# A change to a kernel

A Trainium2 kernel in raw Bass. Each change is traced through the code before it is run; then its result is given, and at the end why.

## The inputs

From the reference program:

~~~python
kernel_name = 'mk_adj_resnorm_d2_adj_r2_bc81e4'
_drawn_inputs = setup_inputs
def setup_inputs(seed: int=0):
    np.random.seed(seed)
    _w = jnp.asarray
    def _rec_inputs():
        import jax
        import jax.numpy as jnp
        _gk = jax.random.key(seed)
        x = -0.0005207 + 1.001 * jax.random.normal(jax.random.fold_in(_gk, 1), (8192, 128), jnp.float32)
        _a = jax.random.bernoulli(jax.random.fold_in(_gk, 2), 0.00195312, (8192, 8192))
        _a = jnp.logical_or(_a, jnp.swapaxes(_a, -1, -2))
        _a = jnp.logical_or(_a, jnp.eye(8192, dtype=bool))
        adj = _a.astype(jnp.int32)
        return (x, adj)
    x, adj = _rec_inputs()
    def _L0_gnn_setup():
        import jax, jax.numpy as jnp
        import numpy as np
        N = 4096
        D_IN = 128
        D_OUT = 128
        NEG_INF = -9000000000000000.0
        key = jax.random.key(seed)
        k1, k2, k3, k4 = jax.random.split(key, 4)
        node_features = jax.random.normal(k1, (N, D_IN), dtype=jnp.float32)
        adjacency_matrix = jax.random.randint(k2, (N, N), 0, 2, dtype=jnp.int32)
        W = jax.random.normal(k3, (D_OUT, D_IN), dtype=jnp.float32) / np.sqrt(D_IN)
        b_W = jnp.zeros((D_OUT,), dtype=jnp.float32)
        a_vec = jax.random.normal(k4, (2 * D_OUT,), dtype=jnp.float32) / np.sqrt(2 * D_OUT)
        b_a = jnp.zeros((1,), dtype=jnp.float32)
        return {'node_features': node_features, 'adjacency_matrix': adjacency_matrix, 'W': W, 'b_W': b_W, 'a_vec': a_vec, 'b_a': b_a}
    _L0_gnn_all = _L0_gnn_setup()
    _L0_gnn_in = {k: v for k, v in _L0_gnn_all.items() if k in ('W', 'b_W', 'a_vec', 'b_a')}
    del _L0_gnn_all
    def _L1_gnn_setup():
        import jax, jax.numpy as jnp
        import numpy as np
        N, IN_DIM, OUT_DIM = (4096, 128, 128)
        NEG_INF = -1000000000.0
        key = jax.random.key(seed)
        k1, k2, k3, k4 = jax.random.split(key, 4)
        X = jax.random.normal(k1, (N, IN_DIM), dtype=jnp.float32)
        A = jax.random.randint(k2, (N, N), 0, 2).astype(jnp.int32)
        W_fc = jax.random.normal(k3, (IN_DIM, OUT_DIM), dtype=jnp.float32) * (1.0 / np.sqrt(IN_DIM))
        b_fc = jnp.zeros((OUT_DIM,), dtype=jnp.float32)
        w_att = jax.random.normal(k4, (2 * OUT_DIM,), dtype=jnp.float32) * (1.0 / np.sqrt(2 * OUT_DIM))
        b_att = jnp.zeros((), dtype=jnp.float32)
        return {'X': X, 'A': A, 'W_fc': W_fc, 'b_fc': b_fc, 'w_att': w_att, 'b_att': b_att}
    _L1_gnn_all = _L1_gnn_setup()
    _L1_gnn_in = {k: v for k, v in _L1_gnn_all.items() if k in ('W_fc', 'b_fc', 'w_att', 'b_att')}
    del _L1_gnn_all
    return {'x': x, 'adj': adj, 'L0_gnn_W': _L0_gnn_in['W'], 'L0_gnn_b_W': _L0_gnn_in['b_W'], 'L0_gnn_a_vec': _L0_gnn_in['a_vec'], 'L0_gnn_b_a': _L0_gnn_in['b_a'], 'L1_gnn_W_fc': _L1_gnn_in['W_fc'], 'L1_gnn_b_fc': _L1_gnn_in['b_fc'], 'L1_gnn_w_att': _L1_gnn_in['w_att'], 'L1_gnn_b_att': _L1_gnn_in['b_att']}
def setup_inputs(seed=0):
    import zlib
    import numpy as np
    out = dict(_drawn_inputs(seed))
    spreads = {'L0_gnn_b_W': (0.0, 0.1), 'L1_gnn_b_fc': (0.0, 0.1)}
    factors = {}
    for name, (base, spread) in spreads.items():
        noise = np.random.default_rng([zlib.crc32(name.encode()), seed]).standard_normal(out[name].shape)
        drawn = base * np.exp(spread * noise) if base else spread * noise
        out[name] = jnp.asarray(drawn.astype(out[name].dtype))
    for name, factor in factors.items():
        out[name] = (out[name] * factor).astype(out[name].dtype)
    return out
~~~

## The kernel

This version passes the check below. Parts that the changes do not touch are left out, as marked.

~~~python
def build_two_layer_gat(nc, x, adj, w0, w0t, b0_col, b0, a12, ba, w1, b1, watt, packer, eye, out):
    import concourse.bass as bass
    from concourse import mybir
    from contextlib import ExitStack
    dt = mybir.dt
    F32, F16, F8 = dt.float32, dt.float16, dt.float8e4
    FLAG = dt.float8e3
    U8, U16, U32, I8, I32 = dt.uint8, dt.uint16, dt.uint32, dt.int8, dt.int32
    ALU, ACT, AX = mybir.AluOpType, mybir.ActivationFunctionType, mybir.AxisListType
    MAX = bass.bass_isa.ReduceOp.max
    ds = bass.ds
    P = 128
    N, D = x.shape
    TILES = N // P
    QUARTERS = 4
    CH = N // QUARTERS
    JQ = CH // P
    JH = TILES // 2
    QK = CH // (2 * P)
    WCOLS = CH // 2
    HALF = D + 1
    COLS = 2 * HALF
# ... lines 23 to 25 left out
    GJ = 8
    NG = TILES // GJ
    SLOPE = 0.2
    EPS = 1e-5
    LO = 2.0 ** 11
    TOP = 2.0 ** 25
    MASK = 0x4040
# ... lines 33 to 39 stand in the diff
    x_tiles = x.rearrange("(k p e) d -> e k p d", p=P, e=2)
    out_tiles = out.rearrange("(k p e) d -> e k p d", p=P, e=2)
    words_dram = nc.dram_tensor("words_dram", (TILES, P, WCOLS), U16, kind="Internal").ap()
    xh_dram = nc.dram_tensor("xh_dram", (TILES, P, 2 * D), F32, kind="Internal").ap()
    def row(dram, t):
        return dram[ds(t, 1)].rearrange("o p d -> p (o d)")
# ... lines 46 to 48 left out
    with ctx:
        def sb(name, shape, dtype):
            return ctx.enter_context(nc.sbuf_tensor(name, shape, dtype))
        def pb(name, shape, dtype):
            return ctx.enter_context(nc.psum_tensor(name, shape, dtype))
        def sem(name):
            return ctx.enter_context(nc.semaphore(name))
        s2_row = sb("s2_row", [P, N], F32)
        wts_pos = sb("wts_pos", [P, TILES, COLS], F16)
        wts_neg = sb("wts_neg", [P, TILES, COLS], F16)
        adj_in = sb("adj_in", [P, QUARTERS, CH], I32)
        h1_all = adj_in[:, :, :].rearrange("p q c -> p (q c)").bitcast(F32).rearrange("p (t d) -> p t d", d=D)
        present = sb("present", [P, QUARTERS, CH], U8)
        words_in = present[:, :, :].rearrange("p q c -> p (q c)").bitcast(U16).rearrange(
            "p (s w) -> p s w", w=WCOLS)
        edges = sb("edges", [P, QUARTERS, CH], U8)
        codes = sb("codes", [P, 2, CH], U8)
        words = sb("words", [P, 2, QK, P], U16)
# ... lines 67 to 73 left out
        XBUFS = 4
        acc = sb("acc", [P, 2, 2 * COLS], F32)
        early = NG // 2
        under_masks = masks[:, 1].rearrange("p a k i -> p (a k i)").bitcast(F32)
        slots_pos = [scratch[:, n % 2, :] for n in range(NG)]
        low_wts = wts_pos[:, :, :].rearrange("p t c -> p (t c)").bitcast(F32)
        slots_neg = [under_masks[:, n * GJ * D:(n + 1) * GJ * D] for n in range(early)] + [
# ... lines 81 to 88 stand in the diff
        num = scratch[:, 0, 6 * D:6 * D + HALF]
        guarded = sb("guarded", [P, HALF], F32)
        pre = scratch[:, 0, 4 * D:6 * D].rearrange("p (b d) -> p b d", b=2)
        w0_sb = sb("w0_sb", [P, D], F32)
        h_rhs = sb("h_rhs", [P, D + 2], F32)
        b0_row = sb("b0_row", [P, D], F32)
        w1_sb = sb("w1_sb", [P, D], F32)
        eye_sb = sb("eye_sb", [P, P], F32)
        rep = sb("rep", [P, P], F32)
        x1T_sb = rep
        ones = w0_sb
        b1_row = sb("b1_row", [P, D], F32)
        wdst_row = sb("wdst_row", [P, D], F32)
        mean_row = sb("mean_row", [P, HALF], F32)
        hsum = h_rhs[:, 0:D]
        a12_sb = sb("a12_sb", [P, 2], F32)
        b0_sb = sb("b0_sb", [P, 1], F32)
        dn = sb("dn", [P, 2, TILES, 2], F16)
        ba_sb = sb("ba_sb", [P, 1], F32)
        s12 = sb("s12", [P, TILES, 2], F32)
        s_dst = sb("s_dst", [P, TILES], F32)
# ... lines 110 to 114 left out
        beta = sb("beta", [P, TILES], F32)
        v = sb("v", [P, 2, TILES], F32)
# ... lines 117 to 123 stand in the diff
        minus_half = sb("minus_half", [P, 1], F32)
        iszero = sb("iszero", [P, 1], F32)
        rden = sb("rden", [P, 2], F32)
# ... lines 127 to 129 left out
        rstd = sb("rstd", [P, 2], F32)
        psum = pb("psum", [P, 8, 512], F32)
# ... lines 132 to 137 stand in the diff
        const_in, eye_in, later_in = sem("const_in"), sem("eye_in"), sem("later_in")
        x_in_landed = [sem(f"x_in_landed{k}") for k in range(XSLOTS)]
        small_done, h_rhs_ready = sem("small_done"), sem("h_rhs_ready")
        xT_done, xT_copied = sem("xT_done"), sem("xT_copied")
        h_done, h_added, h_out = sem("h_done"), sem("h_added"), sem("h_out")
        s2_done, s2_copied = sem("s2_done"), sem("s2_copied")
        setup = sem("setup")
        hmax_in, hmax_out = sem("hmax_in"), sem("hmax_out")
        hsum_done, h_summed = sem("hsum_done"), sem("h_summed")
        bias_ready, rows_in, rows_out, exp_out = sem("bias_ready"), sem("rows_in"), sem("rows_out"), sem("exp_out")
        scaled, s12_made = sem("scaled"), sem("s12_made")
# ... lines 149 to 151 left out
        den_step = sem("den_step")
        adj_landed = [sem(f"adj_landed{q}") for q in range(QUARTERS)]
        present_made, signs_made, branch_made = sem("present_made"), sem("signs_made"), sem("branch_made")
        edges_low, edges_high = sem("edges_low"), sem("edges_high")
        pairs_made, codes_made = sem("pairs_made"), sem("codes_made")
        words_turned = [sem("words_turned0"), sem("words_turned1")]
        words_stored = [sem("words_stored0"), sem("words_stored1")]
        masks_made, acc_done, acc_copied = sem("masks_made"), sem("acc_done"), sem("acc_copied")
        x_res_landed = [sem("x_res_landed0"), sem("x_res_landed1")]
        fold, stats_made, veps_made, rstd_made = sem("fold"), sem("stats_made"), sem("veps_made"), sem("rstd_made")
        x1_made, x1T_done, x1T_copied, h1_done = sem("x1_made"), sem("x1T_done"), sem("x1T_copied"), sem("h1_done")
        h1_biased, h1_made, hsum_added = sem("h1_biased"), sem("h1_made"), sem("hsum_added")
# ... lines 164 to 171 stand in the diff
        fold1, stats1, veps1, rstd1, out_made = sem("fold1"), sem("stats1"), sem("veps1"), sem("rstd1"), sem("out_made")
        out_stored = [sem("out_stored0"), sem("out_stored1")]
        act_passed, dve_passed, pe_passed, sp_passed = sem("act_passed"), sem("dve_passed"), sem("pe_passed"), sem("sp_passed")
        block = ctx.enter_context(nc.Block())
        CONSTS = 6
        LATER = 3
        def product(engine, slot, vkind, g, src):
            return engine.tensor_tensor(
                slot.rearrange("p (j d) -> p j d", d=D), src[:, GJ * g:GJ * (g + 1), :],
                vK[:, vkind, GJ * g:GJ * (g + 1)].unsqueeze(2).to_broadcast([P, GJ, D]), ALU.mult)
        def denominator_columns(engine, wts, vkind, g):
            return engine.tensor_copy(wts[:, GJ * g:GJ * (g + 1), :].rearrange("p j (s c) -> p j s c", s=2)[:, :, :, D],
                                      dn[:, vkind, GJ * g:GJ * (g + 1), :])
        def high_half(wts, slot, g, scale):
            return nc.scalar.mul(wts[:, GJ * g:GJ * (g + 1), 0:D], slot.rearrange("p (j d) -> p j d", d=D), scale)
        def low_half(wts, vkind, slot, g):
            denominator_columns(nc.vector, wts, vkind, g)
# ... lines 189 to 201 stand in the diff
            return masks[:, 1 if isinstance(t, int) and t in (2, 3) else 0, b]
        @block.sync
        def _(sp):
            def load_x(c):
                if c >= XSLOTS:
                    sp.wait_ge(xT_done, c - XSLOTS + 1)
# ... lines 208 to 277 left out
            iteration(1)
            iteration(2)
            with sp.Fori(0, (TILES - 8) // 2) as u:
# ... lines 281 to 288 stand in the diff
                             xh_dram[GJ * g:GJ * (g + 1), :, D:2 * D].rearrange("t p d -> p t d")).then_inc(
                    h1_in[g], 16)
            def load_words(t, b, first=False):
                if not first:
                    sp.wait_ge(any_made, t - 1)
                sp.dma_start(words_in[:, b, :], row(words_dram, t)).then_inc(words_landed[b], 16)
            def load_x1(t, b, first=False):
                if first:
                    sp.wait_ge(fold, STEPS0 * (TILES - 1 + b))
                else:
                    sp.wait_ge(fold1, STEPS1 * (t - 1))
                sp.dma_start(x_res[:, b, :], xh_dram[ds(t, 1), :, 0:D].rearrange(
                    "o p d -> p (o d)")).then_inc(x1_landed[b], 16)
# ... lines 302 to 323 stand in the diff
                for b in range(2):
                    t = 2 * u + b + 2
                    load_words(t + 2, b)
                    load_x1(t, b)
                    store_out(b, u)
            for b in range(2):
                load_x1(TILES - 2 + b, b)
                store_out(b, JH - 2)
# ... lines 332 to 336 left out
        def _(act):
# ... lines 338 to 432 left out
            def iteration(n, u=0, last=False):
                copy_acc(n - 1, u)
                if n >= 3:
                    copy_x1T(n - 2, u)
                if not last:
                    make_present(0, n + 3, u)
                    make_present(1, n + 3, u)
                    make_signs(2, n + 3, u)
                    make_present(2, n + 3, u)
                    make_signs(3, n + 3, u)
                    make_present(3, n + 3, u)
                if n == 2:
                    copy_x1T(0)
            iteration(1)
            iteration(2)
# ... lines 448 to 483 stand in the diff
            nc.vector.memset(minus_half[:, :], -0.5)
            nc.vector.memset(eps[:, :], EPS)
            dve.wait_ge(small_done, 1)
            nc.vector.tensor_copy(h_rhs[:, D:D + 2], small_ps[:, 0:2]).then_inc(h_rhs_ready, 1)
            nc.vector.tensor_tensor(cst[:, 8:9], small_ps[:, 2:3], ba_sb[:, 0:1], ALU.add).then_inc(h_rhs_ready, 1)
# ... lines 489 to 554 left out
            def step(ins):
                steps[0] += 1
                ins.then_inc(setup, 1)
                dve.wait_ge(setup, steps[0])
# ... lines 559 to 572 left out
            def scales(layer_done):
                step(nc.vector.tensor_scalar(cst[:, 5:6], cst[:, 1:2], 1e-30, None, ALU.max))
                step(nc.vector.tensor_scalar(cst[:, 5:6].bitcast(I32), cst[:, 5:6].bitcast(I32), 0x7F800000,
                                             None, ALU.bitwise_and))
                step(nc.vector.reciprocal(cst[:, 6:7], cst[:, 5:6]))
                nc.vector.tensor_scalar(cst[:, 8:9], cst[:, 6:7], 1.0 / N, None, ALU.mult)
                step(nc.vector.tensor_scalar(cst[:, 7:8], cst[:, 6:7], TOP, None, ALU.mult))
            def scaled_v(kinds):
                if 1 in kinds:
                    nc.vector.tensor_scalar(vK[:, 1, :], v[:, 1, :], cst[:, 7:8], None, ALU.mult)
                else:
                    nc.vector.tensor_scalar(vK[:, 1, :], v[:, 0, :], cst[:, 7:8], 1.0 / LO, ALU.mult, ALU.mult)
                nc.vector.tensor_scalar(vK[:, 0, :], v[:, 0, :], cst[:, 7:8], None, ALU.mult).then_inc(scaled, 1)
            def scaled_denominators(kinds):
                for kind in kinds:
                    nc.vector.tensor_scalar(vD[:, kind, :], v[:, kind, :], TOP, None, ALU.mult).then_inc(den_step, 1)
                den_steps[0] += len(kinds)
                dve.wait_ge(den_step, den_steps[0])
            def denominators(kinds):
                for kind in kinds:
                    nc.vector.tensor_scalar(dn[:, kind, :, 0], vD[:, kind, :], 1.0 / LO, None, ALU.mult).then_inc(den_step, 1)
                dve.wait_ge(den_step, den_steps[0] + len(kinds))
                for kind in kinds:
                    nc.vector.scalar_tensor_tensor(dn[:, kind, :, 1], dn[:, kind, :, 0], -LO, vD[:, kind, :],
                                                   ALU.mult, ALU.add).then_inc(den_step, 1)
                den_steps[0] += 2 * len(kinds)
                dve.wait_ge(den_step, den_steps[0])
            def unpack(src, dst, odd):
                for q in range(QUARTERS):
                    left = 6 - 2 * q - odd
                    last = nc.vector.tensor_scalar(
                        dst[:, QK * q:QK * (q + 1)].rearrange("p k i -> p (k i)").bitcast(U16),
                        src.rearrange("p k i -> p (k i)"), abs(left), MASK,
                        ALU.logical_shift_left if left >= 0 else ALU.logical_shift_right, ALU.bitwise_and)
                return last
            def make_masks(n, u=0):
                t, b = 2 * u + n, n % 2
                dve.wait_ge(words_turned[b], 16 * (u + n // 2 + 1))
                if n >= 2:
                    dve.wait_ge(acc_done, t - 1)
                unpack(words[:, b], masks[:, b, 1], 0)
                unpack(words[:, b], masks[:, b, 0], 1).then_inc(masks_made, 1)
            den_steps = [0]
# ... lines 616 to 640 stand in the diff
                chained(nc.vector.bn_stats(bn[:, :], pre[:, b, :]))
                dve.sem_inc(dve_passed, 1)
                nc.vector.bn_aggr(mv[:, b, :], bn[:, :]).then_inc(stats, 1)
            def normalise(t, b, ready, made, stored, nth):
# ... lines 645 to 647 left out
                nc.vector.tensor_scalar(xh[:, b, 0:D], pre[:, b, :], mv[:, b, 0:1], rstd[:, b:b + 1],
                                        ALU.subtract, ALU.mult).then_inc(made, 1)
            def finish_h1(n, u=0):
                t, b = 2 * u + n, n % 2
                dve.wait_ge(h1_done, t + 1)
                if n:
# ... lines 654 to 663 stand in the diff
                    dve.wait_ge(lo_pos, n - 1)
                product(nc.vector, slots_pos[n], 0, g, h_all).then_inc(y_pos, 1)
                if n in neg_on_dve:
                    if n >= early + 2:
                        dve.wait_ge(lo_neg, n - 1)
                    product(nc.vector, slots_neg[n], 1, g, h_all).then_inc(y_neg_dve, 1)
# ... lines 670 to 674 left out
            for n in range(NG):
# ... lines 676 to 688 left out
                if n in (2, 4, 7):
                    make_edges_low((2, 4, 7).index(n) + 1)
                if n == 5:
                    dve.wait_ge(lo_neg, early)
                    make_masks(1)
                dve.wait_ge(hi_pos, n + 1)
# ... lines 695 to 719 stand in the diff
                    finish_h1(0)
            iteration(1)
            iteration(2)
# ... lines 723 to 775 stand in the diff
            with dve.Fori(0, (TILES - 4) // 2) as u:
                for k in range(2):
                    iteration1(2 * u + k + 3, 1 - k, u + 2, 16 * u + 48)
            iteration1(TILES - 1, 1, JH, None, last=True)
            iteration1(TILES, 0, JH, None, last=True)
        @block.gpsimd
        def _(pool):
            pool.wait_ge(hmax_in, CHUNKS + 1)
            nc.gpsimd.partition_all_reduce(cst[:, 0:2], cst[:, 0:2], P, MAX).then_inc(hmax_out, 1)
            def inverse_std(t, b, made, veps_s, done):
                pool.wait_ge(made, t + 1)
                nc.gpsimd.tensor_tensor(veps[:, :], mv[:, b, 1:2], eps[:, :], ALU.add).then_inc(veps_s, 1)
                pool.wait_ge(veps_s, t + 1)
                nc.gpsimd.tensor_tensor(rstd[:, b:b + 1], veps[:, :], minus_half[:, :], ALU.pow).then_inc(done, 1)
            def add_h(t, b):
                pool.wait_ge(h1_made, t + 1)
                nc.gpsimd.tensor_tensor(hsum[:, :], hsum[:, :], xh[:, b, D:2 * D], ALU.add).then_inc(hsum_added, 1)
# ... lines 793 to 798 stand in the diff
                    inverse_std(t, 1 - k, stats_made, veps_made, rstd_made)
                    add_h(t - 1, k)
# ... lines 801 to 822 stand in the diff
        @block.tensor
        def _(pe):
# ... lines 825 to 867 left out
            def multiply(t, b, jobs=()):
# ... lines 869 to 871 left out
                for j in range(TILES):
                    n, j = j, TILES - 1 - j
                    for kind, wts in ((1, wts_neg), (0, wts_pos)):
                        last = nc.tensor.matmul(acc_ps[b][kind][:, 0:COLS], stationary(masks[:, b, kind], j),
# ... lines 876 to 880 left out
            def transpose_x1(t, b):
                pe.wait_ge(x1_made, t + 1)
                nc.tensor.transpose(x1T_ps[:, 0:P], xh[:, b, 0:D], eye_sb[:, :]).then_inc(x1T_done, 1)
            def make_h1(t, older=True):
                pe.wait_ge(x1T_copied, t + 1)
# ... lines 886 to 899 stand in the diff
            pe.wait_ge(h_rhs_ready, 4)
            for j in range(TILES - 1, -1, -1):
                last = nc.tensor.matmul(mean_ps[:, 0:D], ones[:, :], h_all[:, j, :], start=(j == TILES - 1),
                                        stop=(j == 0))
                if j % GJ == 0:
# ... lines 905 to 907 left out
            def share(t, n):
                for j in range(TILES - 1 - GJ * n, TILES - 1 - GJ * (n + 1), -1):
                    for kind, wts in ((1, wts_neg), (0, wts_pos)):
                        last = nc.tensor.matmul(acc_ps[t][kind][:, 0:COLS], stationary(masks[:, t, kind], j),
# ... lines 912 to 915 left out
            for n in range(NG):
                pe.wait_ge(lo_pos, n + 1)
                pe.wait_ge(lo_neg, n + 1)
                done = share(0, n)
                if n == NG - 1:
                    done.then_inc(acc_done, 1)
                if n == late:
                    pe.wait_ge(masks_made, 2)
                    for m in range(late):
                        share(1, m)
# ... lines 926 to 962 stand in the diff
                    multiply1(2 * u + b, b)
def kernel(x, adj, L0_gnn_W, L0_gnn_b_W, L0_gnn_a_vec, L0_gnn_b_a, L1_gnn_W_fc, L1_gnn_b_fc, L1_gnn_w_att,
# ... lines 965 to 982 left out
    ins = [nc.dram_tensor(name, a.shape, mybir.dt.from_np(a.dtype), kind="ExternalInput").ap()
# ... lines 984 to 987 left out
~~~

## The check

Each version is built for the chip and then run in the instruction-level simulator with its race detector on. The run must end, and the outputs must be finite and agree with the reference within bounds. A version can fail by a data race, a semaphore race, a deadlock, NaN or inf, wrong values, a read of memory that it has not written, or a refusal by the build. The simulator fills memory that was never written with NaN and refuses most reads of bytes that still belong to an earlier tile.

## Change 1, to the kernel above

~~~diff
--- before.py
+++ after.py
@@ -33,7 +33,7 @@
     NEG_BYTE = 31
     POS_BITS = 0x20202020
     STEPS0 = 8
-    STEPS1 = 7
+    STEPS1 = 8
     adj_v = adj.rearrange("(k p e) (q c) -> e k p q c", p=P, e=2, q=QUARTERS)
     x_chunks = x.rearrange("(c k p e) d -> c p k (e d)", k=XT // 2, p=P, e=2)
     XSLOTS = 4
@@ -81,8 +81,14 @@
             (low_wts[:, 0:GJ * D], acc[:, :, :].rearrange("p b c -> p (b c)")[:, 0:GJ * D])[n % 2]
             for n in range(early, NG)]
         neg_on_dve = (0, 3, 6)
-        slots1 = [wts_neg[:, :, :].rearrange("p t c -> p (t c)").bitcast(F32)[:, g * GJ * D:(g + 1) * GJ * D]
-                  for g in range(NG)]
+        FIRST = NG - 1
+        TA = GJ * FIRST
+        wts_first = s2_row[:, :].bitcast(F16)[:, 0:TA * COLS].rearrange("p (t c) -> p t c", c=COLS)
+        flat_edges = edges[:, :, :].rearrange("p q c -> p (q c)").bitcast(F32)
+        flat_present = present[:, :, :].rearrange("p q c -> p (q c)").bitcast(F32)
+        slots1 = (flat_edges[:, 0:GJ * D], flat_edges[:, GJ * D:2 * GJ * D], flat_present[:, GJ * D:2 * GJ * D],
+                  codes[:, :, :].rearrange("p b c -> p (b c)").bitcast(F32))
+        y1_on_dve = (0, 1)
         x_res = sb("x_res", [P, 2, D], F32)
         xh = scratch[:, 0, 0:4 * D].rearrange("p (b d) -> p b d", b=2)
         total = scratch[:, 1, 0:COLS]
@@ -117,7 +123,9 @@
         vK = sb("vK", [P, 2, TILES], F32)
         vD = guarded[:, 0:2 * TILES].rearrange("p (k t) -> p k t", k=2)
         chunk_max = sb("chunk_max", [P, CHUNKS], F32)
-        hmax_t = sb("hmax_t", [P, TILES], F32)
+        top = sb("top", [P, 4], F32)
+        k1 = sb("k1", [P, 8], F32)
+        scale_first = sb("scale_first", [P, 1], F32)
         cst = sb("cst", [P, 10], F32)
         sig_bias = sb("sig_bias", [P, 1], F32)
         eps = sb("eps", [P, 1], F32)
@@ -132,6 +140,8 @@
         bank = [psum[:, i, :] for i in range(8)]
         acc_ps = [(bank[0], bank[1]), (bank[2], bank[3])]
         x1T_ps, h1_ps = bank[6], bank[7]
+        top_ps, square_ps = bank[6][:, 2 * P:3 * P], bank[4]
+        acc1_ps = [(bank[0], bank[1]), (bank[2], bank[3]), (bank[4], bank[5])]
         xT_ps, s2_ps, small_ps, mean_ps = bank[0:2], bank[6:8], bank[7], bank[5]
         def h_ps(b):
             return psum[:, 2 + 2 * b:4 + 2 * b, 0:2 * (D + 2)].rearrange("p n (k c) -> p n k c", c=D + 2)
@@ -164,8 +174,9 @@
         xh_stored = [sem("xh_stored0"), sem("xh_stored1")]
         h1_in = [sem(f"h1_in{g}") for g in range(NG)]
         max1_in, max1_out = sem("max1_in"), sem("max1_out")
-        y1, hi1, lo1 = sem("y1"), sem("hi1"), sem("lo1")
-        y1_pool, left1, lo1_pool = sem("y1_pool"), sem("left1"), sem("lo1_pool")
+        y1_dve, y1_act, hi1, lo1 = sem("y1_dve"), sem("y1_act"), sem("hi1"), sem("lo1")
+        shifted, scale_made = sem("shifted"), sem("scale_made")
+        squared, squares_summed, k1_in, k1_out = sem("squared"), sem("squares_summed"), sem("k1_in"), sem("k1_out")
         words_landed = [sem("words_landed0"), sem("words_landed1")]
         any_made, masks1_made, acc1_done, acc1_copied = sem("any_made"), sem("masks1_made"), sem("acc1_done"), sem("acc1_copied")
         x1_landed = [sem("x1_landed0"), sem("x1_landed1")]
@@ -189,13 +200,6 @@
             return nc.vector.scalar_tensor_tensor(
                 wts[:, GJ * g:GJ * (g + 1), HALF:HALF + D], wts[:, GJ * g:GJ * (g + 1), 0:D], -LO,
                 slot.rearrange("p (j d) -> p j d", d=D), ALU.mult, ALU.add)
-        def left_over(wts, slot, g):
-            blocks = slot.rearrange("p (j d) -> p j d", d=D)
-            return nc.gpsimd.tensor_tensor(blocks, blocks, wts[:, GJ * g:GJ * (g + 1), 0:D], ALU.subtract)
-        def low_from_left_over(wts, slot, g):
-            return nc.scalar.mul(wts[:, GJ * g:GJ * (g + 1), HALF:HALF + D], slot.rearrange("p (j d) -> p j d", d=D), LO)
-        pool_groups = [g for g in range(NG) if g % 3 == 2 or g == NG - 1]
-        dve_groups = [g for g in range(NG) if g not in pool_groups]
         def stationary(mask, j):
             return mask[:, j // 2, :].rearrange("p (i e) -> p i e", e=2)[:, :, j % 2].bitcast(F8)
         def mask1(t, b):
@@ -281,8 +285,8 @@
                 for k in range(2):
                     iteration(k + 3, u)
             iteration(TILES - 5)
-            for t in range(TILES - 4, TILES):
-                iteration(t, fed=False, turned=t + 2 < TILES, stored=t + 1 < TILES)
+            for t in range(TILES - 4, TILES - 2):
+                iteration(t, fed=False)
             sp.wait_ge(present_made, 4 * TILES)
             def load_h1(g):
                 sp.dma_start(h1_all[:, GJ * g:GJ * (g + 1), :],
@@ -302,22 +306,24 @@
             def store_out(b, u):
                 sp.wait_ge(out_made, 2 * u + b + 1)
                 sp.dma_start(node_rows(out_tiles, b, u), xh[:, b, 0:D]).then_inc(out_stored[b], 16)
-            for b in range(2):
-                sp.wait_ge(words_stored[b], 16 * JH)
+            for g in range(FIRST):
+                load_h1(g)
+            iteration(TILES - 2, fed=False, turned=False)
             sp.wait_ge(edges_high, TILES)
             for t in range(2):
+                sp.wait_ge(words_stored[t], 16 * JH)
                 load_words(t, t, first=True)
-            sp.wait_ge(xh_stored[0], 16 * (JH - 1))
-            sp.wait_ge(xh_stored[1], 16 * (JH - 1))
-            for g in range(NG - 1):
-                load_h1(g)
+            iteration(TILES - 1, fed=False, turned=False, stored=False)
+            for b in range(2):
+                sp.wait_ge(xh_stored[b], 16 * (JH - 1))
+            sp.dma_start(h1_all[:, TA:TILES - 2, :],
+                         xh_dram[TA:TILES - 2, :, D:2 * D].rearrange("t p d -> p t d")).then_inc(h1_in[FIRST], 16)
+            load_x1(0, 0, first=True)
             for t in range(TILES - 2, TILES):
                 store_xh(t)
             for b in range(2):
                 sp.wait_ge(xh_stored[b], 16 * JH)
-            load_h1(NG - 1)
-            for t in range(2):
-                load_x1(t, t, first=True)
+            load_x1(1, 1, first=True)
             for t in (0, 1):
                 load_words(t + 2, t)
             with sp.Fori(0, (TILES - 4) // 2) as u:
@@ -448,36 +454,59 @@
             with act.Fori(0, (TILES - 6) // 2) as u:
                 for k in range(2):
                     iteration(k + 3, u)
-            for t in range(TILES - 3, TILES):
-                iteration(t, last=True)
+            def high_first(g):
+                if g == 0:
+                    act.wait_ge(branch_made, TILES)
+                if g in y1_on_dve:
+                    act.wait_ge(y1_dve, g + 1)
+                else:
+                    act.wait_ge(h1_in[g], 16)
+                    if g >= len(slots1):
+                        act.wait_ge(lo1, g - len(slots1) + 1)
+                    slot = slots1[g % len(slots1)].rearrange("p (j d) -> p j d", d=D)
+                    for j in range(GJ):
+                        last = nc.scalar.mul(slot[:, j, :], h1_all[:, GJ * g + j, :],
+                                             vK[:, 0, GJ * g + j:GJ * g + j + 1])
+                    last.then_inc(y1_act, 1)
+                    act.wait_ge(y1_act, g - len(y1_on_dve) + 1)
+                high_half(wts_first, slots1[g % len(slots1)], g, 1.0 / LO).then_inc(hi1, 1)
+            iteration(TILES - 3, last=True)
+            act.wait_ge(shifted, 1)
+            nc.scalar.activation(v[:, 0, 0:TA], s_dst[:, 0:TA], ACT.Exp, bias=top[:, 1:2]).then_inc(exp_out, 1)
+            for g in y1_on_dve:
+                high_first(g)
+            act.wait_ge(scaled, 2)
+            act.wait_ge(words_turned[1], 16 * JH)
+            high_first(2)
+            iteration(TILES - 2, last=True)
+            high_first(3)
+            high_first(4)
+            iteration(TILES - 1, last=True)
+            high_first(5)
             copy_x1T(TILES - 2)
+            high_first(6)
             copy_acc(TILES - 1)
             copy_x1T(TILES - 1)
-            act.wait_ge(max1_out, 3)
-            nc.scalar.activation(v[:, 0, :], s_dst[:, :], ACT.Exp, bias=cst[:, 3:4]).then_inc(exp_out, 1)
-            def lo_half1(g):
-                act.wait_ge(left1, pool_groups.index(g) + 1)
-                low_from_left_over(wts_pos, slots1[g], g).then_inc(lo1_pool, 1)
-            for g in range(NG):
-                if g in pool_groups:
-                    act.wait_ge(y1_pool, pool_groups.index(g) + 1)
-                    high_half(wts_pos, slots1[g], g, 1.0).then_inc(hi1, 1)
-                else:
-                    act.wait_ge(y1, dve_groups.index(g) + 1)
-                    high_half(wts_pos, slots1[g], g, 1.0 / LO).then_inc(hi1, 1)
-                if g - 1 in pool_groups:
-                    lo_half1(g - 1)
-            lo_half1(NG - 1)
-            def copy_acc1(t, b, older=True):
+            act.wait_ge(shifted, 2)
+            nc.scalar.activation(v[:, 0, TA:TILES], s_dst[:, TA:TILES], ACT.Exp, bias=top[:, 3:4]).then_inc(exp_out, 1)
+            nc.scalar.activation(scale_first[:, :], top[:, 0:1], ACT.Exp, bias=top[:, 3:4]).then_inc(scale_made, 1)
+            act.wait_ge(y1_dve, len(y1_on_dve) + 1)
+            high_half(wts_neg, slots1[0], FIRST, 1.0 / LO).then_inc(hi1, 1)
+            def copy_acc1(n, u=0):
+                t, b = 2 * u + n, n % 2
                 act.wait_ge(acc1_done, t + 1)
-                if older:
+                if n == 0:
+                    act.wait_ge(scale_made, 1)
+                if n >= 2:
                     act.wait_ge(fold1, STEPS1 * (t - 2) + 1)
-                nc.scalar.copy(acc[:, b, 0:COLS], acc_ps[b][0][:, 0:COLS]).then_inc(acc1_copied, 1)
-            copy_acc1(0, 0, older=False)
-            copy_acc1(1, 1, older=False)
-            with act.Fori(1, JH) as u:
-                for b in range(2):
-                    copy_acc1(2 * u + b, b)
+                first, rest = acc1_ps[2 if n == 2 else b]
+                nc.scalar.mul(acc[:, b, 0:COLS], first[:, 0:COLS], scale_first[:, 0:1])
+                nc.scalar.copy(acc[:, b, COLS:2 * COLS], rest[:, 0:COLS]).then_inc(acc1_copied, 1)
+            for t in range(4):
+                copy_acc1(t)
+            with act.Fori(0, (TILES - 4) // 2) as u:
+                for k in range(2):
+                    copy_acc1(k + 4, u)
         @block.vector
         def _(dve):
             nc.vector.memset(sig_bias[:, :], -32.0)
@@ -616,25 +645,23 @@
             scales(0)
             dve.wait_ge(exp_out, 1)
             scaled_v((0, 1))
-            def fold_tile(done, t, b, two_branches, copied, landed, nth, stats):
+            def fold_tile(done, t, b, descale, copied, landed, nth, stats):
                 n = [0]
-                count = STEPS0 if two_branches else STEPS1
+                count = STEPS0
                 def chained(ins):
                     n[0] += 1
                     ins.then_inc(done, 1)
                     dve.wait_ge(done, count * t + n[0])
                 dve.wait_ge(copied, t + 1)
-                src = acc[:, b, 0:COLS]
-                if two_branches:
-                    chained(nc.vector.tensor_tensor(total[:, :], acc[:, b, 0:COLS], acc[:, b, COLS:2 * COLS], ALU.add))
-                    src = total[:, :]
+                chained(nc.vector.tensor_tensor(total[:, :], acc[:, b, 0:COLS], acc[:, b, COLS:2 * COLS], ALU.add))
+                src = total[:, :]
                 chained(nc.vector.scalar_tensor_tensor(num[:, :], src[:, HALF:COLS], 1.0 / LO, src[:, 0:HALF],
                                                        ALU.mult, ALU.add))
                 chained(nc.vector.tensor_scalar(iszero[:, :], num[:, D:HALF], 0.0, None, ALU.is_equal))
                 chained(nc.vector.scalar_tensor_tensor(guarded[:, :], mean_row[:, :], iszero[:, 0:1], num[:, :],
                                                        ALU.mult, ALU.add))
                 chained(nc.vector.reciprocal(rden[:, 0:1], guarded[:, D:HALF]))
-                chained(nc.vector.tensor_scalar(rden[:, 1:2], rden[:, 0:1], cst[:, 5:6], None, ALU.mult))
+                chained(nc.vector.tensor_scalar(rden[:, 1:2], rden[:, 0:1], descale, None, ALU.mult))
                 dve.wait_ge(landed, nth)
                 chained(nc.vector.scalar_tensor_tensor(pre[:, b, :], guarded[:, 0:D], rden[:, 1:2], x_res[:, b, :],
                                                        ALU.mult, ALU.add))
@@ -654,10 +681,10 @@
                     dve.wait_ge(hsum_added, t)
                 nc.vector.tensor_tensor(xh[:, b, D:2 * D], h1_ps[:, 0:D], b1_row[:, :], ALU.add).then_inc(h1_biased, 1)
                 dve.wait_ge(h1_biased, t + 1)
+                if n >= TILES - 2:
+                    nc.vector.tensor_tensor(h1_all[:, n, :], h1_ps[:, 0:D], b1_row[:, :], ALU.add)
                 nc.vector.scalar_tensor_tensor(num[:, 0:D], xh[:, b, D:2 * D], 1.0, wdst_row[:, :], ALU.mult,
-                                               ALU.mult, accum_out=s_dst[:, ds(t, 1)])
-                nc.vector.tensor_reduce(hmax_t[:, ds(t, 1)], xh[:, b, D:2 * D], AX.X, ALU.max,
-                                        apply_absolute_value=True).then_inc(h1_made, 1)
+                                               ALU.mult, accum_out=s_dst[:, ds(t, 1)]).then_inc(h1_made, 1)
             def products(n):
                 g = NG - 1 - n
                 if n >= 2:
@@ -695,25 +722,82 @@
                 low_half(wts_pos, 0, slots_pos[n], g).then_inc(lo_pos, 1)
                 dve.wait_ge(hi_neg, n + 1)
                 low_half(wts_neg, 1, slots_neg[n], g).then_inc(lo_neg, 1)
+            dve.wait_ge(later_in, 16 * LATER)
+            nc.vector.tensor_tensor(b0_row[:, :], w1_sb[:, :], w1_sb[:, :], ALU.mult).then_inc(squared, 1)
             dve.wait_ge(hsum_done, 1)
             nc.vector.memset(mean_row[:, D:HALF], 1.0)
             step(nc.vector.tensor_scalar(mean_row[:, 0:D], mean_ps[:, 0:D], cst[:, 8:9], None, ALU.mult))
-            def iteration(n, u=0, masked=True, coded=True, branched=True):
+            def bound_features():
+                dve.wait_ge(squares_summed, 1)
+                step(nc.vector.tensor_reduce(k1[:, 4:5], square_ps[:, 0:D], AX.X, ALU.max))
+                nc.vector.tensor_scalar(k1[:, 4:5], k1[:, 4:5], float(D), 1e-30, ALU.mult, ALU.max).then_inc(k1_in, 1)
+                nc.vector.tensor_reduce(k1[:, 6:7], b1_row[:, :], AX.X, ALU.max, apply_absolute_value=True)
+            def scale_features():
+                dve.wait_ge(k1_out, 1)
+                step(nc.vector.scalar_tensor_tensor(k1[:, 7:8], k1[:, 5:6], k1[:, 4:5], k1[:, 6:7], ALU.mult, ALU.add))
+                step(nc.vector.tensor_scalar(k1[:, 0:1].bitcast(I32), k1[:, 7:8].bitcast(I32), 0x7F800000,
+                                             None, ALU.bitwise_and))
+                step(nc.vector.reciprocal(k1[:, 1:2], k1[:, 0:1]))
+                nc.vector.tensor_scalar(k1[:, 3:4], k1[:, 1:2], 1.0 / N, None, ALU.mult)
+                step(nc.vector.tensor_scalar(k1[:, 2:3], k1[:, 1:2], TOP, None, ALU.mult))
+            def largest(nth, last):
+                dve.wait_ge(h1_made, last)
+                nc.vector.tensor_reduce(top[:, 2:3], s_dst[:, 0:last], AX.X, ALU.max).then_inc(max1_in, 1)
+            def shift(nth):
+                dve.wait_ge(max1_out, nth)
+                at = 2 * nth - 2
+                step(nc.vector.tensor_reduce(top[:, at:at + 1], top_ps, AX.X, ALU.max))
+                nc.vector.tensor_scalar(top[:, at + 1:at + 2], top[:, at:at + 1], -1.0, None, ALU.mult).then_inc(
+                    shifted, 1)
+            def scaled_v1(first, last):
+                nc.vector.tensor_scalar(vK[:, 0, first:last], v[:, 0, first:last], k1[:, 2:3], None, ALU.mult).then_inc(
+                    scaled, 1)
+            def denominators1(first, last):
+                step(nc.vector.tensor_scalar(vD[:, 0, first:last], v[:, 0, first:last], TOP, None, ALU.mult))
+                step(nc.vector.tensor_scalar(dn[:, 0, first:last, 0], vD[:, 0, first:last], 1.0 / LO, None, ALU.mult))
+                step(nc.vector.scalar_tensor_tensor(dn[:, 0, first:last, 1], dn[:, 0, first:last, 0], -LO,
+                                                    vD[:, 0, first:last], ALU.mult, ALU.add))
+            def product1(g):
+                dve.wait_ge(h1_in[g], 16)
+                product(nc.vector, slots1[0 if g == FIRST else g], 0, g, h1_all).then_inc(y1_dve, 1)
+            def low1(g):
+                dve.wait_ge(hi1, g + 1)
+                low_half(wts_neg if g == FIRST else wts_first, 0, slots1[0 if g == FIRST else g % len(slots1)],
+                         g).then_inc(lo1, 1)
+            def join_words1(t, b, nth):
+                dve.wait_ge(words_landed[b], nth)
+                flat = words[:, b].rearrange("p k i -> p (k i)")
+                nc.vector.scalar_tensor_tensor(flat, words_in[:, b, :], 1, words_in[:, b, :],
+                                               ALU.logical_shift_right, ALU.bitwise_or).then_inc(any_made, 1)
+            def unpack1(t, b, older=False):
+                dve.wait_ge(any_made, t + 1)
+                if older:
+                    dve.wait_ge(acc1_done, t - 1)
+                unpack(words[:, b], mask1(t, b), 0).then_inc(masks1_made, 1)
+            def iteration(n, u=0, masked=True, coded=True, branched=True, beside=(), after=()):
                 t = 2 * u + n
                 if masked:
                     make_masks(n + 1, u)
+                if n == 2:
+                    bound_features()
                 if coded:
                     make_edges_high(n + 2, u)
                     make_codes(n + 2, u)
-                fold_tile(fold, t - 1, 1 - n % 2, True, acc_copied, x_res_landed[(n - 1) % 2],
+                fold_tile(fold, t - 1, 1 - n % 2, cst[:, 5:6], acc_copied, x_res_landed[(n - 1) % 2],
                           16 * (u + (n - 1) // 2 + 1), stats_made)
+                for job in after:
+                    job()
                 if branched:
                     make_branch(n + 3, u)
                 if n >= 2:
                     if n >= 3:
                         finish_h1(n - 2, u)
+                for job in beside:
+                    job()
                 normalise(t - 1, 1 - n % 2, rstd_made, x1_made, xh_stored[(n - 1) % 2],
                           16 * (u + (n - 1) // 2) if n >= 3 else None)
+                if n == 2:
+                    scale_features()
                 if branched:
                     make_edges_low(n + 3, u)
                 if n == 2:
@@ -723,53 +807,48 @@
             with dve.Fori(0, (TILES - 6) // 2) as u:
                 for k in range(2):
                     iteration(k + 3, u)
-            iteration(TILES - 3, branched=False)
-            iteration(TILES - 2, coded=False, branched=False)
-            iteration(TILES - 1, masked=False, coded=False, branched=False)
+            iteration(TILES - 3, branched=False, after=(lambda: largest(1, TA),))
+            shift(1)
+            dve.wait_ge(signs_made, 2 * TILES)
+            dve.wait_ge(exp_out, 2)
+            scaled_v1(0, TA)
+            dve.wait_ge(scaled, 2)
+            product1(0)
+            product1(1)
+            denominators1(0, TA)
+            low1(0)
+            iteration(TILES - 2, coded=False, branched=False, after=(lambda: low1(1), lambda: low1(2)))
+            dve.wait_ge(acc_done, TILES - 1)
+            def masks1_first(t):
+                join_words1(t, t, 16)
+                unpack1(t, t)
+            iteration(TILES - 1, masked=False, coded=False, branched=False,
+                      after=(lambda: masks1_first(0),), beside=(lambda: low1(3),))
+            masks1_first(1)
+            low1(4)
             finish_h1(TILES - 2)
-            def make_masks1(t, b, older=True, nth=None):
-                dve.wait_ge(words_landed[b], nth)
-                flat = words[:, b].rearrange("p k i -> p (k i)")
-                nc.vector.scalar_tensor_tensor(flat, words_in[:, b, :], 1, words_in[:, b, :],
-                                               ALU.logical_shift_right, ALU.bitwise_or).then_inc(any_made, 1)
-                dve.wait_ge(any_made, t + 1)
-                if older:
-                    dve.wait_ge(acc1_done, t - 1)
-                elif t < 2:
-                    dve.wait_ge(acc_done, TILES - 1)
-                unpack(words[:, b], mask1(t, b), 0).then_inc(masks1_made, 1)
-            make_masks1(0, 0, older=False, nth=16)
-            make_masks1(1, 1, older=False, nth=16)
-            fold_tile(fold, TILES - 1, 1, True, acc_copied, x_res_landed[1], 16 * JH, stats_made)
+            low1(5)
+            low1(6)
+            fold_tile(fold, TILES - 1, 1, cst[:, 5:6], acc_copied, x_res_landed[1], 16 * JH, stats_made)
+            join_words1(2, 0, 32)
             normalise(TILES - 1, 1, rstd_made, x1_made, xh_stored[1], 16 * (JH - 1))
+            unpack1(2, 0)
             finish_h1(TILES - 1)
-            dve.wait_ge(h1_made, TILES)
-            nc.vector.tensor_reduce(cst[:, 0:1], s_dst[:, :], AX.X, ALU.max)
-            nc.vector.tensor_reduce(cst[:, 1:2], hmax_t[:, :], AX.X, ALU.max).then_inc(max1_in, 1)
-            dve.wait_ge(max1_out, 1)
-            nc.vector.tensor_scalar(cst[:, 3:4], cst[:, 0:1], -1.0, None, ALU.mult).then_inc(max1_out, 2)
-            scales(1)
-            dve.wait_ge(exp_out, 2)
-            scaled_v((0,))
-            scaled_denominators((0,))
-            dve.wait_ge(scaled, 2)
-            def low1(g):
-                dve.wait_ge(hi1, g + 1)
-                low_half(wts_pos, 0, slots1[g], g).then_inc(lo1, 1)
-            for n, g in enumerate(dve_groups):
-                dve.wait_ge(h1_in[g], 16)
-                product(nc.vector, slots1[g], 0, g, h1_all).then_inc(y1, 1)
-                if n == 0:
-                    denominators((0,))
-                if n:
-                    low1(dve_groups[n - 1])
-            low1(dve_groups[-1])
+            largest(2, TILES)
+            shift(2)
+            dve.wait_ge(exp_out, 3)
+            scaled_v1(TA, TILES)
+            dve.wait_ge(scaled, 3)
+            product1(FIRST)
+            denominators1(TA, TILES)
+            low1(FIRST)
             dve.wait_ge(hsum_done, 2)
-            nc.vector.tensor_scalar(mean_row[:, 0:D], h1_ps[:, 0:D], cst[:, 8:9], None, ALU.mult)
+            nc.vector.tensor_scalar(mean_row[:, 0:D], h1_ps[:, 0:D], k1[:, 3:4], None, ALU.mult)
             def iteration1(t, b, nth, nth_w, last=False, older=True):
-                if not last:
-                    make_masks1(t + 1, 1 - b, older=not isinstance(t, int) or t > 2, nth=nth_w)
-                fold_tile(fold1, t - 1, 1 - b, False, acc1_copied, x1_landed[1 - b], 16 * nth, stats1)
+                if not last and (not isinstance(t, int) or t > 1):
+                    join_words1(t + 1, 1 - b, nth_w)
+                    unpack1(t + 1, 1 - b, older=not isinstance(t, int) or t > 2)
+                fold_tile(fold1, t - 1, 1 - b, k1[:, 0:1], acc1_copied, x1_landed[1 - b], 16 * nth, stats1)
                 normalise(t - 1, 1 - b, rstd1, out_made, out_stored[1 - b], 16 * (nth - 1) if older else None)
             iteration1(1, 1, 1, 32, older=False)
             iteration1(2, 0, 1, 32, older=False)
@@ -793,6 +872,8 @@
             pool.wait_ge(hsum_done, 1)
             nc.gpsimd.memset(hsum[:, :], 0.0)
             inverse_std(0, 0, stats_made, veps_made, rstd_made)
+            pool.wait_ge(k1_in, 1)
+            nc.gpsimd.tensor_tensor(k1[:, 5:6], k1[:, 4:5], minus_half[:, :], ALU.pow).then_inc(k1_out, 1)
             with pool.Fori(0, (TILES - 2) // 2) as u:
                 for k in range(2):
                     t = 2 * u + k + 1
@@ -801,22 +882,6 @@
             inverse_std(TILES - 1, 1, stats_made, veps_made, rstd_made)
             add_h(TILES - 2, 0)
             add_h(TILES - 1, 1)
-            pool.wait_ge(max1_in, 1)
-            nc.gpsimd.partition_all_reduce(cst[:, 0:2], cst[:, 0:2], P, MAX).then_inc(max1_out, 1)
-            pool.wait_ge(den_step, 7)
-            def subtract1(n):
-                g = pool_groups[n]
-                pool.wait_ge(hi1, g + 1)
-                denominator_columns(nc.gpsimd, wts_pos, 0, g)
-                left_over(wts_pos, slots1[g], g).then_inc(left1, 1)
-            for n, g in enumerate(pool_groups):
-                pool.wait_ge(h1_in[g], 16)
-                product(nc.gpsimd, slots1[g], 1, g, h1_all).then_inc(y1_pool, 1)
-                if n == 1:
-                    pool.wait_ge(den_step, 9)
-                if n:
-                    subtract1(n - 1)
-            subtract1(len(pool_groups) - 1)
             with pool.Fori(0, JH) as u:
                 for b in range(2):
                     inverse_std(2 * u + b, b, stats1, veps1, rstd1)
@@ -886,14 +951,19 @@
                 if older:
                     pe.wait_ge(h1_made, t)
                 nc.tensor.matmul(h1_ps[:, 0:D], x1T_sb[:, :], w1_sb[:, :], start=True, stop=True).then_inc(h1_done, 1)
+            def turn_top(nth):
+                pe.wait_ge(max1_in, nth)
+                nc.tensor.transpose(top_ps, top[:, 2:3].to_broadcast([P, P]), eye_sb[:, :]).then_inc(max1_out, 1)
             def iteration(n, u=0):
                 t, b = 2 * u + n, n % 2
                 jobs = []
                 if n >= 2:
                     at = (44, 56) if n == 2 else (6, 24)
                     jobs += [(at[0], lambda: transpose_x1(t - 2, b)), (at[1], lambda: make_h1(t - 2, older=n > 2))]
+                if n == TILES - 3:
+                    jobs.append((46, lambda: turn_top(1)))
                 if n == TILES - 1:
-                    jobs += [(48, lambda: transpose_x1(t - 1, 1 - b)), (60, lambda: make_h1(t - 1))]
+                    jobs += [(46, lambda: transpose_x1(t - 1, 1 - b)), (56, lambda: make_h1(t - 1))]
                 multiply(t, b, jobs)
             pe.wait_ge(later_in, 16 * LATER)
             pe.wait_ge(h_out, CHUNKS)
@@ -926,37 +996,47 @@
                 if n >= late:
                     done = share(1, n)
             done.then_inc(acc_done, 1)
+            pe.wait_ge(squared, 1)
+            nc.tensor.matmul(square_ps[:, 0:D], ones[:, :], b0_row[:, :], start=True, stop=True).then_inc(squares_summed, 1)
             iteration(2)
-            with pe.Fori(0, (TILES - 4) // 2) as u:
+            with pe.Fori(0, (TILES - 6) // 2) as u:
                 for k in range(2):
                     iteration(k + 3, u)
+            iteration(TILES - 3)
+            iteration(TILES - 2)
             iteration(TILES - 1)
-            transpose_x1(TILES - 1, 1)
-            make_h1(TILES - 1)
-            pe.wait_ge(hsum_added, TILES)
-            pe.wait_ge(h1_made, TILES)
-            nc.tensor.matmul(h1_ps[:, 0:D], ones[:, :], hsum[:, :], start=True, stop=True).then_inc(hsum_done, 1)
-            pe.wait_ge(masks1_made, 2)
-            for g in range(NG):
-                if g in pool_groups:
-                    pe.wait_ge(lo1_pool, pool_groups.index(g) + 1)
-                else:
-                    pe.wait_ge(lo1, dve_groups.index(g) + 1)
-                for b in range(2):
-                    for j in range(GJ * g, GJ * (g + 1)):
-                        done = nc.tensor.matmul(acc_ps[b][0][:, 0:COLS], stationary(mask1(b, b), j),
-                                                wts_pos[:, j, :], start=(j == 0), stop=(j == TILES - 1))
-                    if g == NG - 1:
-                        done.then_inc(acc1_done, 1)
+            def add_mean():
+                pe.wait_ge(hsum_added, TILES)
+                pe.wait_ge(h1_made, TILES)
+                nc.tensor.matmul(h1_ps[:, 0:D], ones[:, :], hsum[:, :], start=True, stop=True).then_inc(hsum_done, 1)
+            def group1(to, mask, wts, g, first, last):
+                for j in range(GJ * g, GJ * (g + 1)):
+                    done = nc.tensor.matmul(to[:, 0:COLS], stationary(mask, j), wts[:, j, :],
+                                            start=(j == GJ * first), stop=(j == GJ * last + GJ - 1))
+                return done
+            between = {(0, 6): lambda: transpose_x1(TILES - 1, 1), (1, 1): lambda: make_h1(TILES - 1),
+                       (1, 3): lambda: turn_top(2), (2, 3): add_mean}
+            for t in range(3):
+                pe.wait_ge(masks1_made, t + 1)
+                if t < 2:
+                    pe.wait_ge(acc_copied, TILES - 1 + t)
+                for g in range(FIRST):
+                    if (t, g) in between:
+                        between[t, g]()
+                    if t == 0:
+                        pe.wait_ge(lo1, g + 1)
+                    group1(acc1_ps[t][0], mask1(t, t % 2), wts_first, g, 0, FIRST - 1)
+            pe.wait_ge(lo1, NG)
+            for t in range(3):
+                group1(acc1_ps[t][1], mask1(t, t % 2), wts_neg, FIRST, FIRST, FIRST).then_inc(acc1_done, 1)
             def multiply1(t, b):
                 pe.wait_ge(masks1_made, t + 1)
                 pe.wait_ge(acc1_copied, t - 1)
                 pe.sem_inc(pe_passed, 1)
-                for j in range(TILES):
-                    last = nc.tensor.matmul(acc_ps[b][0][:, 0:COLS], stationary(mask1(t, b), j),
-                                            wts_pos[:, j, :], start=(j == 0), stop=(j == TILES - 1))
-                last.then_inc(acc1_done, 1)
-            multiply1(2, 0)
+                for g in range(NG):
+                    done = group1(acc1_ps[b][g // FIRST], mask1(t, b), wts_neg if g == FIRST else wts_first, g,
+                                  FIRST if g == FIRST else 0, FIRST if g == FIRST else FIRST - 1)
+                done.then_inc(acc1_done, 1)
             multiply1(3, 1)
             with pe.Fori(2, JH) as u:
                 for b in range(2):
~~~

### Trace

1. Hunks in order.
 - Constants: `STEPS1` 7 to 8.
 - Buffers: `wts_first` lies over `s2_row`. The four `slots1` lie over `edges`, the upper half of `present`, and `codes`. `top`, `k1` and `scale_first` replace `hmax_t`.
 - PSUM: `top_ps` in bank 6, `square_ps` in bank 4, `acc1_ps[2]` in banks 4 and 5.
 - Semaphores: `y1_dve`, `y1_act`, `shifted`, `scale_made`, `squared`, `squares_summed`, `k1_in`, `k1_out`.
 - Helpers: the Pool left-over helpers go.
 - SP: iterations 62 and 63 move behind the `load_h1` loads, and the last loads are reordered.
 - ACT: `high_first` is interleaved, and `copy_acc1` makes two copies.
 - DVE: `fold_tile` takes `descale`. `finish_h1` writes `h1_all` for tiles 62 and 63. `join_words1`/`unpack1` replace `make_masks1`, and layer 1 starts early.
 - Pool: a `pow` on `k1` is added, and the layer 1 share of the weights is removed.
 - PE: `turn_top`, the squares matmul, `group1`, and three layer 1 tiles at the start.

2. Sizes. N = 8192 and TILES = 64, with NG = 8, FIRST = 7, TA = 56 and COLS = 258. `wts_first` needs 56*258 = 14448 fp16 of the 16384 in `s2_row`. `edges` is 8192 bytes, so it holds two slots of 1024 fp32. `flat_present[:, 1024:2048]` is bytes 4096 to 8191. `words_in` buffers 0 and 1 take bytes 0 to 4095 of `present`, so they are disjoint from it. `codes` is 4096 bytes, one slot.

3. Are the old contents of the slots finished with? `make_codes` for tile 63 is in DVE iteration 61 (`n + 2`), and `product1(0)` follows on the same queue behind DVE's wait for `scaled` 2, whose increment comes after `make_codes`. ACT writes slot 2 only after `act.wait_ge(scaled, 2)`. Slot 3 over `codes` needs the turns of tiles 62 and 63. `words_turned[1]` at 16*32 covers 63. `make_masks(62)` waited for `words_turned[0]` at 16*32 before `scaled` reached 2, which covers 62.

4. `s2_row` as weights: `high_first(0)` waits for `branch_made` 64 and `y1_dve` 1, and DVE passed `signs_made` 128 before `product1(0)`. The known readers are done.

5. Early `load_h1(0..6)`: are tiles 0 to 55 in DRAM? `load_h1` shows no wait of its own. Within DVE iteration 59, `normalise(58)` waits for tile 56's store, and iteration 60 waits for tile 57's. SP's stores wait on DVE work by a definition left out, so the exact link is not printed. The `present_made` 256 wait covers the overwritten `adj_in`.

6. First shift. DVE iteration 61 runs `largest(1, 56)` after `fold_tile` of tile 60. PE iteration 61 runs `turn_top(1)` at place 46, after `make_h1(59)` waited for `x1T_copied` 60. So bank 6 is free of ACT's copy. DVE then reads `top_ps`.

7. Is that DVE read ordered before the next PE write into bank 6? That write is `transpose_x1(60)` at place 6 of PE iteration 62, and it waits for `x1_made` 61. The increment comes from `normalise(60)`, which precedes `shift(1)` in DVE order. The shown waits do not cover the read. The columns differ (0:128 against 256:384), but the bank and quadrants are shared. The Trainium skill's PSUM page says two engines at one bank and quadrant collide even at disjoint columns. PE must run some 24 places between `turn_top` and this transpose, so an actual overlap depends on timing. This is a possible fault, kept for the ranking.

8. ACT and DVE in iteration 62. DVE `low1(1)` and `low1(2)` wait for `hi1` 2 and 3. ACT reaches `high_first(2)` after `scaled` 2, with `h1_in[2]` loaded before SP iteration 62. No cycle is visible. `low1(3)` in DVE iteration 63 waits for `hi1` 4. ACT runs `high_first(3)` after `iteration(62)`, whose `copy_x1T(60)` needs the transpose of tile 60. That is available.

9. Layer 1 words. SP issues `load_words(0, 0)` and `load_words(1, 1)` before its iteration 63. Each puts 16 on its `words_landed`. DVE `masks1_first(0)` and `masks1_first(1)` wait for 16. Met.

10. Next is `join_words1(2, 0, 32)`, placed on DVE after `fold_tile` of tile 63 and before `normalise(TILES - 1, ...)`. It waits for `words_landed[0]` at 32. Which increment takes it from 16 to 32? Only `load_words(2, 0)`, issued by `for t in (0, 1): load_words(t + 2, t)`. The previous version waited for 16 at tile 0 and 32 at tile 2 on this semaphore, so no earlier unseen increment exists.

11. SP before that load, in printed order: `load_x1(0, 0, first=True)` waits for `fold` 8*63 = 504. Then `store_xh(62)` and `store_xh(63)`, then `sp.wait_ge(xh_stored[b], 16 * JH)` for both b. Then `load_x1(1, 1, first=True)` waits for `fold` 512, and only then comes `load_words(2, 0)`, whose own wait `any_made` 1 is met.

12. What does `xh_stored[1]` at 512 need? It needs the store of tile 63's `xh` row. That row is 2*D wide: `xh[:, 1, 0:D]` from `normalise(63)` and `xh[:, 1, D:2*D]` from `finish_h1(63)`. The body of `store_xh` is left out. Any ordered store must wait for those writes (`h1_made` 64, or at the least `x1_made` 64). Both increments come after `join_words1(2, 0, 32)` on DVE's one in-order queue.

13. Does another path release it? PE `transpose_x1(63)` at (0, 6) waits for `x1_made` 64, which DVE has not given. `make_h1(63)` and `turn_top(2)` are behind it. ACT's `copy_x1T(63)` waits for that transpose. Pool's `add_h(63)` waits for `h1_made` 64. Nothing else issues `load_words`. The removed order had only the 16-count waits before tile 63's normalise, and the 32-count wait came in `iteration1(1, ...)` after `finish_h1(63)`. The move creates the cycle: DVE waits for the words, SP waits for the store, and the store waits for DVE.

14. Remaining places. `copy_acc1` for n = 2 uses banks 4 and 5, and its `fold1` wait is 8*0+1, the step that reads `acc`. `square_ps` is read under `squares_summed`. The Pool `pow` on `k1` takes SBUF operands only. In layer 1 `descale` is `k1[:, 0:1]`, an fp32 pointer scalar. The mean matmul at (2, 3) waits for `hsum_added` 64 and `h1_made` 64, so it is also behind the cycle.

15. Ranking. The cycle of steps 10 to 13 does not depend on timing: on every schedule `words_landed[0]` stays at 16 while DVE asks for 32. The bank 6 overlap of step 7 lies earlier in the program, but its columns are disjoint and whether it is reported is uncertain. The forecast is a hang near the end of layer 0, with a race on bank 6 as the second candidate.

Verdict before the run: it deadlocks (chance of passing: 3 in 100).

### Result

The version failed with a data race.

~~~text
PsumBankConflict: PSUM bank conflict (core 0): PE WRITE(psum) and the earlier DVE READ(psum) both use PSUM bank 6, partitions 0-31, and nothing orders them: the earlier instruction is DVE instruction #1691 and engine PE is only synchronized with DVE instructions through #1690.
Prior Instruction I-1700 : DVE TensorReduce wait:S[max1_out]>=1 out=[dt.float32@top_set:[[4, 128], [1, 1]]] in=[dt.float32@psum_set+3328:[[4096, 128], [1, 128]]] op=AluOpType.max axis=AxisListType.X  update:S[setup]++1
Current Instruction I-3395 :  PE Matmult wait:S[x1_made]>=61 out=[dt.float32@psum_set+3072:[[4096, 128], [1, 128]]] in=[dt.float32@eye_sb_set:[[128, 128], [1, 128]], dt.float32@scratch_set:[[2048, 128], [1, 128]]] start_tensor_calc=True stop_tensor_calc=True is_transpose=True tile_size=(128, 128) tile_position=(0, 0)  update:S[x1T_done]++1
~~~

## Trying a fix

Step 7 found it: DVE #1691 is `shift(1)` reading `top_ps`, and PE's `transpose_x1(60)` waits only for `x1_made` 61, DVE #1690. PE needs `shifted` 1 first. The cycle of steps 10 to 13 remains; `load_words(2, 0)` must precede the last `xh` stores.

~~~diff
--- before.py
+++ after.py
@@ -320,4 +320,5 @@
                          xh_dram[TA:TILES - 2, :, D:2 * D].rearrange("t p d -> p t d")).then_inc(h1_in[FIRST], 16)
             load_x1(0, 0, first=True)
+            load_words(2, 0)
             for t in range(TILES - 2, TILES):
                 store_xh(t)
@@ -325,6 +326,5 @@
                 sp.wait_ge(xh_stored[b], 16 * JH)
             load_x1(1, 1, first=True)
-            for t in (0, 1):
-                load_words(t + 2, t)
+            load_words(3, 1)
             with sp.Fori(0, (TILES - 4) // 2) as u:
                 for b in range(2):
@@ -1004,4 +1004,5 @@
                     iteration(k + 3, u)
             iteration(TILES - 3)
+            pe.wait_ge(shifted, 1)
             iteration(TILES - 2)
             iteration(TILES - 1)
~~~

`shifted` 1 follows the bank 6 read through `setup`, and `shift(1)` needs only PE's tile 61 work, so the new wait closes no cycle. `load_words(2, 0)` waits for `any_made` 1, which DVE gives after folding tile 62 and before it asks for 32. The `words_landed` totals stay the same. The main risk is a further fault late in layer 0 or in layer 1, which the first run never reached, perhaps behind a left-out SP wait. Chance of passing: 77 in 100.

The patched version failed with a data race.

~~~text
RaceCondition: Single-core race (core 0)
WRITE(scratch) without proper synchronization with prior op READ(scratch) that updates xh_stored0 to 512, but this WRITE only waited on xh_stored0 >= 496. The prior op is SDMA packets on HWDGE queue of SP (qSPDynamicHW) engines 0,1,2,3,4,5,6,7,8,9,10,11,12,13,14,15 (#544 on engine 0).
Prior Instruction I-402 :  SP DMACopy wait:S[h1_made]>=63 out=[dt.float32@xh_dram_set+2031616:[[256, 128], [1, 256]]] in=[dt.float32@scratch_set:[[2048, 128], [1, 256]]] queue=qSPDynamicHW mode=Copy oob_is_err=True cce_op=AluOpType.bypass single_packet=False ant_dge_precooked=True  update:S[xh_stored0]+=16
[cut]
~~~

### A second try, on top of the first

The bank 6 fault is gone; another that it hid now shows. The prior read is SP's store of tile 62, after `h1_made` 63, which takes `xh_stored0` to 512. The writer's text is cut. By the printed aliases it is likely layer 1's `normalise(0)` into `xh[:, 0, 0:D]`. `iteration1(1, ..., older=False)` passes no store count, so 496 is left from `normalise(62)`. Before change 1, both `load_x1` calls and `load_h1(NG - 1)` followed SP's waits for 512, and their landings ordered DVE. Change 1 moved `load_x1(0, 0, first=True)` and the last h1 load ahead of the stores. DVE must wait for `xh_stored[0]` at 512 itself, which keeps the early load. Tile 1 needs nothing: `load_x1(1, 1, first=True)` still follows both waits.

~~~diff
--- before.py
+++ after.py
@@ -851,4 +851,5 @@
                 fold_tile(fold1, t - 1, 1 - b, k1[:, 0:1], acc1_copied, x1_landed[1 - b], 16 * nth, stats1)
                 normalise(t - 1, 1 - b, rstd1, out_made, out_stored[1 - b], 16 * (nth - 1) if older else None)
+            dve.wait_ge(xh_stored[0], 16 * JH)
             iteration1(1, 1, 1, 32, older=False)
             iteration1(2, 0, 1, 32, older=False)
~~~

SP issues tile 62's store after `h1_made` 63, long before DVE reaches this wait, so 512 always arrives and no cycle appears. No increment follows 512, so the count cannot race. The first overwrite of buffer 0 is then ordered, and buffer 1 is ordered by `x1_landed[1]`. What remains is a fault further into layer 1: its masks, the two accumulator copies, or values never yet compared. Chance of passing: 80 in 100.

The patched version passed the check.

The passing run confirms the bank 6 order and the one for tile 62's store, and it ends; the patched version was not run on a chip. No run tested the SP hunks alone. "must precede the last `xh` stores" is too strong: before `store_xh(63)` is enough. The patch cures, though both waits stand earlier than they need to: PE could wait at place 6 and DVE just before `normalise(0)`. The cut writer stays inferred, and so does the wait inside `store_xh(63)`, whose body is left out.

## Why change 1 failed

A PSUM read needs an increment after it that the next writer of the same bank and quadrants on another engine waits for, directly or through other waits. Before the change no `top_ps` existed: Pool took the maximum, and at this point of the kernel bank 6 held only `x1T_ps`.

On a chip the fault can raise an error and spoil the read, depending on timing: the Trainium skill's PSUM page measures this collision, with mostly wrong data read.

Likewise, a compute engine may rewrite a buffer that a DMA reads once it is behind that DMA's full count, awaited directly or through other waits, such as one for the landing of a load that was issued behind a wait for that count.

The trace in hindsight. Step 7 found the exact pair and the missing order. Step 15 then ranked it below the hang because "whether it is reported is uncertain". That went against step 7's own citation that disjoint columns still collide. It also treated the race as a matter of timing, although the check runs a race detector.

Step 7 also measured the wrong distance, "some 24 places between `turn_top` and this transpose". What counts is the gap from `x1_made` 61 to the read, which is a single DVE instruction. If PE is already waiting at the transpose, both can start together.

The race comes before tile 63 in the program, so it is met before the hang. No run showed the cycle of steps 10 to 13, because the first try mended it together with the race. By the printed lines it was likely a real second fault, and the patched version does not have it.

Step 11 listed `load_x1(0, 0, first=True)` ahead of the stores but did not ask what its old place had ordered. That hid the fault over tile 62's store.

To carry over. When a new PSUM read shares a bank and quadrant with another tensor, find PE's next write to that bank and check that a wait of PE, on that write or before it, can be met only by an increment ordered after the read. A missing order found this way ranks by its place in the program, even when the columns are disjoint. When a load moves ahead of a wait, ask which later write relied on that load's landing for its order.
